# A change to a kernel

A Trainium2 kernel in raw Bass. Each change is traced through the code before it is run; then its result is given, and at the end why.

## The inputs

From the reference program:

~~~python
kernel_name = 'mk_macaron_d1_jaxref_r8_b58ce0'
_drawn_inputs = setup_inputs
def setup_inputs(seed: int=0):
    np.random.seed(seed)
    _w = jnp.asarray
    def _L0_attn_setup():
        import jax, jax.numpy as jnp
        import numpy as np
        D_MODEL, N_HEADS, N_KV, HEAD_DIM, D_LAT = (128, 8, 2, 128, 32)
        N_REP = N_HEADS // N_KV
        B, T = (2, 256)
        key = jax.random.key(seed)
        ks = jax.random.split(key, 8)
        s = lambda fan_in: 1.0 / np.sqrt(fan_in)
        return {'x': jax.random.normal(ks[0], (B, T, D_MODEL), jnp.float32), 'wq': jax.random.normal(ks[1], (D_MODEL, N_HEADS * HEAD_DIM), jnp.float32) * s(D_MODEL), 'wk_down': jax.random.normal(ks[2], (D_MODEL, N_KV * D_LAT), jnp.float32) * s(D_MODEL), 'wv_down': jax.random.normal(ks[3], (D_MODEL, N_KV * D_LAT), jnp.float32) * s(D_MODEL), 'wk_up': jax.random.normal(ks[4], (D_LAT, HEAD_DIM), jnp.float32) * s(D_LAT), 'wv_up': jax.random.normal(ks[5], (D_LAT, HEAD_DIM), jnp.float32) * s(D_LAT), 'wo': jax.random.normal(ks[6], (N_HEADS * HEAD_DIM, D_MODEL), jnp.float32) * s(N_HEADS * HEAD_DIM)}
    _L0_attn_in = _L0_attn_setup()
    def _L0_ffn_setup():
        import jax, jax.numpy as jnp
        import numpy as np
        TOP_K = 2
        EPS = 1e-10
        key = jax.random.key(seed)
        k1, k2, k3, k4 = jax.random.split(key, 4)
        B, S, H, E = (4, 256, 128, 8)
        tokens = jax.random.normal(k1, (B, S, H), dtype=jnp.float32)
        router_w = jax.random.normal(k2, (E, H), dtype=jnp.float32) * (1.0 / np.sqrt(H))
        router_b = jax.random.normal(k3, (E,), dtype=jnp.float32) * 0.01
        expert_weights = jax.random.normal(k4, (E, H, H), dtype=jnp.float32) * (1.0 / np.sqrt(H))
        return {'tokens': tokens, 'router_w': router_w, 'router_b': router_b, 'expert_weights': expert_weights}
    _L0_ffn_in = _L0_ffn_setup()
    _d = {'L0_attn_x': _L0_attn_in['x'], 'L0_attn_wq': _L0_attn_in['wq'], 'L0_attn_wk_down': _L0_attn_in['wk_down'], 'L0_attn_wv_down': _L0_attn_in['wv_down'], 'L0_attn_wk_up': _L0_attn_in['wk_up'], 'L0_attn_wv_up': _L0_attn_in['wv_up'], 'L0_attn_wo': _L0_attn_in['wo'], 'L0_ffn_router_w': _L0_ffn_in['router_w'], 'L0_ffn_router_b': _L0_ffn_in['router_b'], 'L0_ffn_expert_weights': _L0_ffn_in['expert_weights']}
    _x0 = _d['L0_attn_x']
    _d['L0_attn_x'] = jax.random.normal(jax.random.fold_in(jax.random.key(seed), 1), (4, 1024, 128), dtype=_x0.dtype)
    del _x0
    return _d
def setup_inputs(seed=0):
    import zlib
    import numpy as np
    out = dict(_drawn_inputs(seed))
    spreads = {}
    factors = {}
    for name, (base, spread) in spreads.items():
        noise = np.random.default_rng([zlib.crc32(name.encode()), seed]).standard_normal(out[name].shape)
        drawn = base * np.exp(spread * noise) if base else spread * noise
        out[name] = jnp.asarray(drawn.astype(out[name].dtype))
    for name, factor in factors.items():
        out[name] = (out[name] * factor).astype(out[name].dtype)
    return out
~~~

## The kernel

This version passes the check below. Parts that the changes do not touch are left out, as marked.

~~~python
from contextlib import ExitStack
import concourse.bass as bass
from concourse import mybir
F32 = mybir.dt.float32
F32R = mybir.dt.float32r
BF16 = mybir.dt.bfloat16
FP16 = mybir.dt.float16
ALU = mybir.AluOpType
ACT = mybir.ActivationFunctionType
AX = mybir.AxisListType
NB, T, D = 4, 1024, 128
P = 128
NT = T // P
CH = 512
NC = T // CH
TC = CH // P
NE = 8
NH, NKV, DL = 8, 2, 32
NR = NH // NKV
NU = NH * NC
SCALE = float(D) ** -0.5
# ... lines 22 to 24 left out
MROW = 3 * DL
KROWS = MROW + 2
VCOLS = 3 * DL + 1
BLOCKS = [(c, j) for c in range(NC) for j in range(TC * (c + 1))]
MBLOCKS = [(i, k) for i in range(NT) for k in range(i // TC + 1)]
NBL = len(BLOCKS)
NS = NH * NBL
GS = NS // NKV
# ... lines 33 to 37 left out
NP = 8
NST = 2
MX, ST, OB, FB = 0, 2, 4, 5
NFB = 3
# ... lines 42 to 44 left out
LOAD = 4
FRONT = 8
BACK = FRONT + 34
STACK_1 = 3
VALUES_1 = STACK_1 + PV_LAG
POWER = 4
# ... lines 51 to 54 left out
LOGITS = 14
ROUTE = 16
PICK = 3
ROUTE_SLOTS = 4
Y_BACK = 73
# ... lines 60 to 66 stand in the diff
N_DMA = 16
JOBS = 2 * NT
CONST_STEPS = 9
def last_block(u):
    h, c = divmod(u, NC)
# ... lines 72 to 90 left out
for _m in range(NS):
    if _m % NBL == MAX_LEAD - NBL - ROW_LEAD:
        ENTRIES.append(("row", _m // NBL - 1))
    ENTRIES.append(("block", _m))
ENTRY = {e: n for n, e in enumerate(ENTRIES)}
assert len(ENTRIES) % 2 == 0
def at(k, s):
# ... lines 98 to 103 stand in the diff
def timeline(engine, slot, front, join, back):
    for s in range(CUT, CUT + NS):
        front(0, s)
    def run(k, lo, hi):
        for s in range(lo, hi):
# ... lines 109 to 116 left out
    run(0, -MAX_LEAD, CUT + NS)
    with engine.Fori(1, NB - 1) as k:
        run(k, CUT, CUT + NS)
    run(NB - 1, CUT, CUT + NS)
    for s in range(CUT, CUT + NS):
# ... lines 122 to 124 left out
def macaron(nc, x, wq, wk_down, wv_down, wk_up, wv_up, wo, router_w, router_b, experts, out):
    ctx = ExitStack()
    with ctx:
        def sb(name, shape, dt=F32):
            return ctx.enter_context(nc.sbuf_tensor(name, shape, dt))
        def sem(name):
            return ctx.enter_context(nc.semaphore(name))
        def sems(name, n):
            return [sem(f"{name}{i}") for i in range(n)]
        bank = [ctx.enter_context(nc.psum_tensor(f"bank{i}", [P, CH], F32)) for i in range(8)]
        ident = sb("ident", [P, P])
# ... lines 136 to 140 left out
        wq_sb = sb("wq_sb", [P, NH, D])
        wk_up_sb = sb("wk_up_sb", [DL, D])
        wv_up_sb = sb("wv_up_sb", [DL, D])
        wo_sb = sb("wo_sb", [P, NH, D])
        down_sb = sb("down_sb", [P, 2 * NKV * DL])
        rw_sb = sb("rw_sb", [NE, D])
        rb_sb = sb("rb_sb", [P, NE])
        we_sb = sb("we_sb", [P, NE * D])
        wqT = sb("wqT", [P, NH * D])
        upT = sb("upT", [P, 2 * DL])
        aq_hi = sb("aq_hi", [P, NH * DL], F32R)
        aq_lo = sb("aq_lo", [P, NH * DL], F32R)
        down_hi = sb("down_hi", [P, 2 * NKV * DL], F32R)
        down_lo = sb("down_lo", [P, 2 * NKV * DL], F32R)
        we_hi = sb("we_hi", [P, NE * D], F32R)
        we_lo = sb("we_lo", [P, NE * D], F32R)
        rw_hi = sb("rw_hi", [P, NE], F32R)
        rw_lo = sb("rw_lo", [P, NE], F32R)
        wo_lat = sb("wo_lat", [P, NKV, D])
        x0 = sb("x0", [P, NT, D])
        x1 = sb("x1", [P, NT, D])
        x1_kept = sb("x1_kept", [P, NT, D])
        x2 = sb("x2", [P, NT, D])
        x3 = sb("x3", [P, NT, D])
# ... lines 165 to 170 left out
        xn = sb("xn", [P, NT, D])
        xT_hi = sb("xT_hi", [P, 2, T], F32R)
        xT_lo = sb("xT_lo", [P, 2, T], F32R)
        g_l = sb("g_l", [P, NT, NE])
        g_s = sb("g_s", [P, NT, NE])
        g_e = sb("g_e", [P, NT, NE])
        g_k = sb("g_k", [P, NT, NE])
        g_1 = sb("g_1", [P, NT, NE])
# ... lines 179 to 186 stand in the diff
        k_hi = sb("k_hi", [NKV * DL, T], F32R)
        k_lo = sb("k_lo", [NKV * DL, T], F32R)
        q_stack = sb("q_stack", [KROWS, NH, T], F32R)
        k_stack = sb("k_stack", [KROWS, NKV, T], F32R)
        v_lat = sb("v_lat", [P, NT, NKV, DL])
        v_parts = sb("v_parts", [P, NT, NKV, VCOLS + 1], BF16)
        v_rest = sb("v_rest", [P, NT, DL])
        m_part = sb("m_part", [P, NH, 2, NT])
        m_fin = sb("m_fin", [P, NH, NT])
        mT = sb("mT", [NT, NH, P])
        mT_hi = sb("mT_hi", [NT, NH, P], F32R)
        mT_lo = sb("mT_lo", [NT, NH, P], F32R)
        prob = sb("prob", [P, NP, CH])
        prob_lo = sb("prob_lo", [P, NP, CH], FP16)
        o_sum = sb("o_sum", [P, 2, TC, DL])
# ... lines 202 to 208 stand in the diff
        prep_act = sem("prep_act")
        prep_dve = sem("prep_dve")
        x_loaded = sem("x_loaded")
        bn_done = sems("bn_done", 3)
        stat_step = sems("stat_step", 3)
        rstd_step = sems("rstd_step", 3)
        xn_ready = sems("xn_ready", 3)
        xT_psum = sems("xT_psum", 3)
        xhi_ready = sems("xhi_ready", 3)
        xlo_ready = sems("xlo_ready", 3)
        logits_done = sems("logits_done", 2)
# ... lines 220 to 227 stand in the diff
        kept = sem("kept")
        q_done = sem("q_done")
        k_done = sem("k_done")
        v_done = sem("v_done")
        qhi_ready = sem("qhi_ready")
        qlo_ready = sem("qlo_ready")
        khi_ready = sem("khi_ready")
        klo_ready = sem("klo_ready")
        v_ready = sem("v_ready")
        v_step = sems("v_step", NKV)
        stacked = sems("stacked", NH)
        mx_done = sem("mx_done")
        mx_red = sem("mx_red")
        m_merged = sem("m_merged")
        mT_psum = sem("mT_psum")
        mT_ready = sem("mT_ready")
        mlo_ready = sem("mlo_ready")
        m_row = sems("m_row", 2)
        st_done = sem("st_done")
        p_ready = sem("p_ready")
        split_done = {True: sem("split_pool"), False: sem("split_dve")}
        pv_done = sem("pv_done")
        norm_step = sem("norm_step")
        yT_psum = sem("yT_psum")
        yT_ready = sem("yT_ready")
        attn_done = sem("attn_done")
        x2_ready = sem("x2_ready")
        CREDIT = 1
        def per_expert(ap):
            return ap.unsqueeze(2).to_broadcast([P, NT, NE])
        def upper_half(s, w):
            return prob[:, s % NP, :].bitcast(BF16)[:, 1:2 * w:2]
        def cols(c):
            return slice(c * CH, (c + 1) * CH)
        def others_tiles(b, f):
            if f == 0:
                return (b - 2) * NT + CREDIT
            return min(b + 3, NB) * NT if isinstance(b, int) else (b + 3) * NT
# ... lines 266 to 287 stand in the diff
                                 part[rows, :].bitcast(F32)).then_inc(stacked[g * NR], N_DMA)
                for r in range(NR):
                    rows = slice(r * DL, (r + 1) * DL)
                    for n, part in enumerate((q_hi, q_lo, q_hi)):
                        sp.dma_start(q_stack[n * DL:(n + 1) * DL, g * NR + r, :].bitcast(F32),
                                     part[rows, g, :].bitcast(F32)).then_inc(stacked[g * NR + r], N_DMA)
            def slot(k, s):
                b, ls = at(k, s + ROW_LEAD)
                if ls % NBL == 0 and real(b):
                    h = ls // NBL
                    sp.wait_ge(mlo_ready, b * NH + h + 1)
                    for n, part in enumerate((mT_hi, mT_lo)):
                        sp.dma_start(q_stack[MROW + n:MROW + n + 1, h, :].bitcast(F32),
                                     part[:, h, :].bitcast(F32)).then_inc(m_row[h % 2], N_DMA)
                b, ls = at(k, s)
                if real(b):
                    if ls == STACK_1:
                        stack(b, 1)
                    if ls == KEEP:
                        need(sp, x2_ready, b * NC)
# ... lines 308 to 318 stand in the diff
                pass
            def back(b, s):
                if s == BACK + Y[1] + job_slot(JOBS - 1) + PICK + 1:
                    tokens = out[bass.ds(b, 1)].rearrange("o (t p) d -> p (o t) d", p=P)
                    sp.wait_ge(tile_done[1], (b + 1) * NT + CREDIT)
                    sp.dma_start(tokens, x3[:])\
                        .then_inc(stored, N_DMA)
            timeline(sp, slot, front, join, back)
            sp.wait_ge(stored, NB * N_DMA + CREDIT)
        @block.gpsimd
        def _(pool):
            steps = [0]
            def step(ins):
                ins.then_inc(const_step, 1)
                steps[0] += 1
                pool.wait_ge(const_step, steps[0])
# ... lines 335 to 337 left out
            step(nc.gpsimd.memset(ident[:], 0.0))
            select(ident[:], 0, [[-1, P]], 1)
# ... lines 340 to 346 left out
            assert steps[0] == CONST_STEPS
            def norm_power(b, l):
# ... lines 349 to 351 left out
                nc.gpsimd.tensor_tensor(shift[:, l], neg_mean[:, l], rstd[:, l], ALU.mult).then_inc(rstd_step[l], 1)
            def finish_tile(b, f, t, dst):
                if t == 0:
                    if f == 1:
# ... lines 356 to 371 stand in the diff
                if j is not None and j % 2:
                    finish_tile(b, f, j // 2, dst)
            def slot(k, s):
                b, ls = at(k, s + ROW_LEAD)
                if ls % NBL == 0 and real(b):
                    h = ls // NBL
                    pool.wait_ge(mT_ready, b * 2 * NH + 2 * h + 2)
# ... lines 379 to 381 left out
                if real(b) and on_pool(ls):
                    w = CH - offset(ls)
                    pool.wait_ge(p_ready, b * NS + ls + 1)
                    nc.gpsimd.tensor_tensor(prob_lo[:, ls % NP, 0:w], prob[:, ls % NP, 0:w],
                                            upper_half(ls, w), ALU.subtract).then_inc(split_done[True], 1)
            def front(b, s):
                if s == FRONT + POWER:
                    norm_power(b, 0)
                if s == LN1 + POWER:
                    norm_power(b, 1)
                expert_piece(b, 0, s - FRONT - Y[0], x1)
            def join(b, s):
                pass
            def back(b, s):
                if s == BACK + POWER:
                    norm_power(b, 2)
                expert_piece(b, 1, s - BACK - Y[1], x3)
            timeline(pool, slot, front, join, back)
        @block.scalar
# ... lines 401 to 419 stand in the diff
                    if l == 0:
                        need(act, xT_psum[1], b * NC)
                    elif l == 1:
                        act.wait_ge(xT_psum[0], (b + 1) * NC)
                        need(act, xT_psum[2], (b - 1) * NC)
                    else:
                        act.wait_ge(xT_psum[0], min(b + 3, NB) * NC if isinstance(b, int) else (b + 3) * NC)
                        act.wait_ge(xT_psum[1], min(b + 2, NB) * NC if isinstance(b, int) else (b + 2) * NC)
                for t in range(2 * n, 2 * n + 2):
                    nc.scalar.activation(xn[:, t, :], src[:, t, :], ACT.Identity, bias=shift[:, l, t:t + 1],
                                         scale=rstd[:, l, t:t + 1]).then_inc(xn_ready[l], 1)
            def high_part(b, l, c):
                if c == 0:
                    if l == 0:
                        need(act, v_done, b)
# ... lines 435 to 439 left out
                copy(xT_hi[:, l // 2, cols(c)], bank[FB + c][:]).then_inc(xhi_ready[l], 1)
            def norm_piece(b, l, src, n):
                if 0 <= n - XN < NT // 2:
                    normalise(b, l, src, n - XN)
                if n in (XT, XT + XT_STEP):
# ... lines 445 to 451 stand in the diff
                    act.wait_ge(gate_step[f], (b + 1) * GATE_STEPS)
                    need(act, tile_done[1 - f], others_tiles(b, f))
                if t < 2:
                    need(act, tile_done[f], b * NT + f * CREDIT)
                else:
# ... lines 457 to 464 stand in the diff
                nc.scalar.activation(g_e[:], g_s[:], ACT.Exp).then_inc(gate_exp[f], 1)
            def slot(k, s):
                b, ls = at(k, s + ROW_LEAD)
                if ls % NBL == 0 and real(b):
                    h = ls // NBL
                    act.wait_ge(mT_psum, b * NH + h + 1)
                    src = bank[MX + ENTRY["row", h if h < NH - 1 else -1] % 2][0:NT, 0:P]
                    copy(mT[:, h, :], src).then_inc(mT_ready, 1)
                    copy(mT_hi[:, h, :], src).then_inc(mT_ready, 1)
                b, ls = at(k, s)
                if real(b):
                    w = CH - offset(ls)
                    act.wait_ge(st_done, b * NS + ls + 1)
                    need(act, pv_done, b * NS + ls - NP + 1)
                    nc.scalar.activation(prob[:, ls % NP, 0:w], bank[ST + ls % NST][:, 0:w], ACT.Exp,
                                         scale=SCALE).then_inc(p_ready, 1)
            def front(b, s):
# ... lines 482 to 487 stand in the diff
                    for h in range(NH):
                        need(act, stacked[h], b * N_DMA * (6 if h % NR == 0 else 3))
                    for c in range(NC):
                        act.wait_ge(k_done, b * NC + c + 1)
                        copy(k_hi[:, cols(c)], bank[FB + c][0:NKV * DL, :]).then_inc(khi_ready, 1)
                if 1 <= s - PROJ <= NKV * NC:
                    n = s - PROJ - 1
                    g, c = divmod(n, NC)
                    act.wait_ge(q_done, b * NKV * NC + n + 1)
                    copy(q_hi[:, g, cols(c)], bank[FB + (n + 2) % NFB][:]).then_inc(qhi_ready, 1)
                if s == PROJ + NKV * NC + 1:
                    act.wait_ge(v_done, b + 1)
                    need(act, v_step[1], b * 4)
                    copy(v_lat[:].rearrange("p t g l -> p (t g l)"), bank[FB][:]).then_inc(v_ready, 1)
            def join(b, s):
                n = s - JOIN
                if 0 <= n < NKV * NC:
                    g, c = divmod(n, NC)
                    act.wait_ge(yT_psum, b * NKV * NC + n + 1)
                    copy(yT[:, g, cols(c)], bank[FB + n % NFB][:]).then_inc(yT_ready, 1)
# ... lines 508 to 514 left out
        def _(dve):
            V = nc.vector
            for e in range(NE):
                V.memset(rank[:, e:e + 1], float(NE - e)).then_inc(set_up, 1)
            V.memset(m_part[:], -3e38).then_inc(set_up, 1)
            V.memset(v_parts[:, :, :, VCOLS - 1:VCOLS], 1.0).then_inc(set_up, 1)
            V.memset(k_stack[MROW:KROWS, :, :].bitcast(F32), -1.0).then_inc(set_up, 1)
            V.memset(g_r[:, 0, :], 0.0).then_inc(y_done[1], CREDIT)
            V.memset(g_r[:, 1, :], 0.0).then_inc(tile_done[1], CREDIT)
# ... lines 524 to 537 stand in the diff
            dve.wait_ge(stored, CREDIT)
            def halves(l, src, tiles):
                for t in tiles:
                    V.bn_stats(stats[:, l, t, :], src[:, t, :]).then_inc(bn_done[l], 1)
            def statistics(b, l, lo, hi):
# ... lines 543 to 550 left out
                step(0, V.tensor_tensor, neg_mean[:, l], mean_e, mean_o, ALU.add)
                step(1, V.tensor_tensor, diff[:, l], mean_e, mean_o, ALU.subtract)
                step(2, V.tensor_tensor, diff[:, l], diff[:, l], diff[:, l], ALU.mult)
                step(3, V.tensor_tensor, var_eps[:, l], sq_e, sq_o, ALU.add)
                step(4, V.tensor_scalar, diff[:, l], diff[:, l], 0.25, LN_EPS, ALU.mult, ALU.add)
                step(5, V.scalar_tensor_tensor, out=var_eps[:, l], in0=var_eps[:, l], scalar=1.0 / D, in1=diff[:, l],
                     op0=ALU.mult, op1=ALU.add)
                step(6, V.tensor_scalar, neg_mean[:, l], neg_mean[:, l], -0.5, None, ALU.mult)
            def low_part(b, l, c):
                dve.wait_ge(xhi_ready[l], b * NC + c + 1)
                low(xT_lo[:, l // 2, cols(c)], bank[FB + c][:], xT_hi[:, l // 2, cols(c)]).then_inc(xlo_ready[l], 1)
# ... lines 562 to 574 left out
            def routing(b, f, lo, hi):
# ... lines 576 to 600 left out
                step(14, V.tensor_tensor, g_l[:], g_e[:], g_1[:], ALU.mult)
                step(15, V.reduce_sum, r[5], g_l[:], AX.X)
                step(16, V.scalar_tensor_tensor, out=r[4], in0=r[4], scalar=EPS, in1=r[5],
                     op0=ALU.mult, op1=ALU.add)
                step(17, V.reciprocal, r[4], r[4])
                step(18, V.tensor_tensor, r[5], r[5], r[4], ALU.mult)
                step(19, V.tensor_scalar, r[6], r[5], EPS, 2.0, ALU.max, ALU.mult)
                step(20, V.reciprocal, r[6], r[6])
                step(21, V.tensor_scalar, r[7], r[5], EPS, 1.0, ALU.mult, ALU.add)
                step(22, V.tensor_tensor, r[7], r[7], r[6], ALU.mult)
                step(23, V.tensor_tensor, r[7], r[7], r[4], ALU.mult)
                step(24, V.tensor_tensor, gate[:, f], g_l[:], per_expert(r[7]), ALU.mult)
            def combine(b, f, j, src):
                t = j // 2
                if t == 0:
                    dve.wait_ge(gate_step[f], (b + 1) * GATE_STEPS)
                    need(dve, tile_done[1 - f], others_tiles(b, f))
                if t < 2:
                    need(dve, tile_done[f], b * NT + f * CREDIT)
# ... lines 620 to 640 stand in the diff
                    dve.wait_ge(tile_done[0], b * NT + j // 2 + 1)
                    halves(1, dst, [j // 2])
            def slot(k, s):
                b, ls = at(k, s - NORM_LAG)
                if real(b) and ls in UNIT_ENDS:
                    u = UNIT_ENDS[ls]
                    h, c = divmod(u, NC)
                    dve.wait_ge(pv_done, b * NS + ls + 1)
                    o = bank[OB][:, 0:TC * VCOLS].rearrange("p (t v) -> p t v", t=TC)
                    V.reciprocal(rden[:, u % 2, :], o[:, :, 3 * DL]).then_inc(norm_step, 1)
                    V.tensor_reduce(out=o_sum[:, u % 2], in_=o[:, :, 0:3 * DL].rearrange("p t (n l) -> p t l n", n=3),
                                    op=ALU.add, axis=AX.X).then_inc(norm_step, 1)
                    dve.wait_ge(norm_step, b * 3 * NU + 3 * u + 2)
                    if u == 0:
                        need(dve, yT_psum, b * NKV * NC)
                    V.tensor_tensor(y_lat[:, c * TC:(c + 1) * TC, h, :], o_sum[:, u % 2],
                                    rden[:, u % 2, :].unsqueeze(2).to_broadcast([P, TC, DL]), ALU.mult)\
                        .then_inc(norm_step, 1)
                b, ls = at(k, s + MAX_LEAD - 1)
                if real(b) and ls % NBL == NBL - 1:
                    h = ls // NBL
                    dve.wait_ge(mx_red, b * NS + ls + 1)
# ... lines 663 to 665 left out
                if real(b):
                    h, (i, kc) = ls // NBL, MBLOCKS[ls % NBL]
                    w = min(CH, (i + 1) * P - kc * CH)
                    dve.wait_ge(mx_done, b * NS + ls + 1)
                    V.reduce_max(m_part[:, h, kc, i:i + 1], bank[MX + ENTRY["block", ls] % 2][:, 0:w], AX.X).then_inc(mx_red, 1)
                b, ls = at(k, s)
                if real(b) and not on_pool(ls):
                    w = CH - offset(ls)
                    dve.wait_ge(p_ready, b * NS + ls + 1)
# ... lines 675 to 678 left out
            def value_parts(b, g):
                part = [v_parts[:, :, g, n * DL:(n + 1) * DL] for n in range(3)]
                if g == 0:
                    dve.wait_ge(v_ready, b + 1)
                need(dve, pv_done, (b - 1) * NS + (g + 1) * GS)
# ... lines 684 to 689 left out
                V.tensor_tensor(part[2], v_rest[:], part[1], ALU.subtract).then_inc(v_step[g], 1)
            def route_slice(b, f, n):
                per = -(-GATE_STEPS // ROUTE_SLOTS)
                routing(b, f, n * per, min(GATE_STEPS, (n + 1) * per))
            def front(b, s):
# ... lines 695 to 702 stand in the diff
                    for c in range(NC):
                        dve.wait_ge(khi_ready, b * NC + c + 1)
                        low(k_lo[:, cols(c)], bank[FB + c][0:NKV * DL, :], k_hi[:, cols(c)]).then_inc(klo_ready, 1)
                if 2 <= s - PROJ <= NKV * NC + 1:
# ... lines 707 to 714 stand in the diff
                if 0 <= c < NC:
                    dve.wait_ge(attn_done, b * NC + c + 1)
                    if c == 0:
                        dve.wait_ge(kept, (b + 1) * N_DMA)
                    tiles = slice(c * TC, (c + 1) * TC)
                    V.tensor_tensor(x2[:, tiles, :], bank[FB + c + 1][:].rearrange("p (t d) -> p t d", t=TC),
                                    x1_kept[:, tiles, :], ALU.add).then_inc(x2_ready, 1)
# ... lines 722 to 724 left out
                norm_piece(b, 2, x2, s - BACK)
                if 0 <= s - BACK - ROUTE < ROUTE_SLOTS:
                    route_slice(b, 1, s - BACK - ROUTE)
                expert_piece(b, 1, s - BACK - Y[1], x2, x3)
            timeline(dve, slot, front, join, back)
# ... lines 730 to 757 stand in the diff
            def transposes(b, l, c):
                if l == 0 and c == 0:
                    need(pe, v_ready, b)
                    need(pe, qlo_ready, b * NKV * NC)
                    need(pe, x2_ready, (b - 1) * NC)
                if l == 1 and c == 0:
                    need(pe, gate_step[1], (b - 2) * GATE_STEPS + 1)
                if l == 2 and c == 0:
                    layer_read(0, min(b + 3, NB) if isinstance(b, int) else b + 3)
                    pe.wait_ge(x2_ready, (b + 1) * NC)
                pe.wait_ge(xn_ready[l], b * NT + (c + 1) * TC)
                for i in range(TC):
                    last = nc.tensor.transpose(bank[FB + c][:, i * P:(i + 1) * P], xn[:, c * TC + i, :], ident[:])
                last.then_inc(xT_psum[l], 1)
            def three(dst, lhs, rhs):
                mm(dst, lhs[0], rhs[0], start=True, stop=False)
                mm(dst, lhs[0], rhs[1], start=False, stop=False)
                return mm(dst, lhs[1], rhs[0], start=False, stop=True)
            def both(hi, lo, *at):
                return hi[at], lo[at]
            def x_part(f, t):
                return both(xT_hi, xT_lo, slice(None), f, slice(t * P, (t + 1) * P))
            def router(b, f, l):
                pe.wait_ge(xlo_ready[l], (b + 1) * NC)
                for t in range(NT):
                    last = three(bank[FB][:, t * NE:(t + 1) * NE], x_part(f, t), (rw_hi[:], rw_lo[:]))
                last.then_inc(logits_done[f], 1)
            def expert_products(b, f, j):
# ... lines 786 to 792 stand in the diff
                    if f == 1:
                        batches = min(b + 3, NB) if isinstance(b, int) else b + 3
                        pe.wait_ge(v_ready, batches)
                        pe.wait_ge(qlo_ready, batches * NKV * NC)
                three(bank[FB + j % NFB][:], x_part(f, t), both(we_hi, we_lo, slice(None), cols(half)))\
                    .then_inc(y_done[f], 1)
            def bank_of(b, entry):
# ... lines 800 to 802 left out
                if what == "block":
                    need(pe, mx_red, before * NS + i + 1)
                else:
                    need(pe, mT_ready, (before * NH + i + 1) * 2)
                return bank[MX + n % 2]
            def maximum(b, ls):
# ... lines 809 to 811 left out
                if ls % NBL == 0:
                    pe.wait_ge(stacked[h], (b + 1) * N_DMA * (6 if h % NR == 0 else 3))
                into = bank_of(b, ("block", ls))
                last = mm(into[:, 0:w], q_stack[0:MROW, h, i * P:(i + 1) * P],
                          k_stack[0:MROW, h // NR, kc * CH:kc * CH + w], start=True, stop=not diagonal)
                if diagonal:
                    last = mm(into[:, w - P:w], ident_b[:], mask_qk[:], start=False, stop=True)
                last.then_inc(mx_done, 1)
            def scores(b, ls):
                h, (c, j) = ls // NBL, BLOCKS[ls % NBL]
# ... lines 822 to 827 stand in the diff
                if diagonal(ls):
                    last = mm(bank[ST + ls % NST][:, 0:P], ident_b[:], mask_kq[:], start=False, stop=True)
                last.then_inc(st_done, 1)
            def values(b, ls):
# ... lines 832 to 835 left out
                if ls % GS == 0:
                    pe.wait_ge(v_step[ls // GS], (b + 1) * 4)
                mine = on_pool(ls)
                pe.wait_ge(split_done[mine], b * splits(NS - 1, mine) + splits(ls, mine))
                if first:
                    need(pe, norm_step, (b * NU + h * NC + c) * 3)
                v = v_parts[:, j, h // NR, 0:VCOLS]
                hi = upper_half(ls, w)
                for n, i in enumerate(range(off // P, TC)):
                    acc = bank[OB][:, i * VCOLS:(i + 1) * VCOLS]
                    mm(acc, hi[:, n * P:(n + 1) * P], v, start=first and i == 0, stop=False, skip_group_check=True)
                    last = mm(acc, prob_lo[:, ls % NP, n * P:(n + 1) * P], v, start=False,
                              stop=final and i == TC - 1, skip_group_check=True)
                last.then_inc(pv_done, 1)
            def slot(k, s):
                b, ls = at(k, s + ROW_LEAD)
                if ls % NBL == 0 and real(b):
                    h = ls // NBL
                    pe.wait_ge(m_merged, b * NH + h + 1)
                    if h < NH - 1:
                        into = bank_of(b, ("row", h))
                    elif isinstance(b, int) and b == NB - 1:
# ... lines 858 to 860 left out
                    nc.tensor.transpose(into[0:NT, 0:P], m_fin[:, h, :], ident[:]).then_inc(mT_psum, 1)
# ... lines 862 to 870 left out
                        values(b, ls)
            def norm_piece(b, l, n):
                if n in (XT, XT + XT_STEP):
                    transposes(b, l, (n - XT) // XT_STEP)
# ... lines 875 to 886 stand in the diff
                              both(xT_hi, xT_lo, slice(None), 0, cols(c))).then_inc(k_done, 1)
                if 1 <= s - PROJ <= NKV * NC:
                    n = s - PROJ - 1
                    g, c = divmod(n, NC)
                    if n in (1, 2):
                        pe.wait_ge(klo_ready, b * NC + n)
                    elif n == 3:
                        pe.wait_ge(qlo_ready, b * NKV * NC + 1)
                    three(bank[FB + (n + 2) % NFB][:], both(aq_hi, aq_lo, slice(None), slice(g * P, (g + 1) * P)),
                          both(xT_hi, xT_lo, slice(None), 0, cols(c))).then_inc(q_done, 1)
                if s == PROJ + NKV * NC + 1:
                    pe.wait_ge(qlo_ready, b * NKV * NC + 2)
                    for t in range(NT):
                        last = three(bank[FB][:, t * nk:(t + 1) * nk], x_part(0, t), (down_hi[:, nk:], down_lo[:, nk:]))
                    last.then_inc(v_done, 1)
            def join(b, s):
                n = s - JOIN
                if n == 0:
                    pe.wait_ge(norm_step, (b + 1) * NU * 3)
                    need(pe, tile_done[1], b * NT + CREDIT)
                    pe.wait_ge(v_ready, min(b + 2, NB) if isinstance(b, int) else b + 2)
                    pe.wait_ge(qlo_ready, (min(b + 2, NB) if isinstance(b, int) else b + 2) * NKV * NC)
                if 0 <= n < NKV * NC:
# ... lines 910 to 912 left out
                    for i in range(TC):
                        last = nc.tensor.transpose(bank[FB + n % NFB][:, i * P:(i + 1) * P],
                                                   y_lat[:, c * TC + i, g * NR:(g + 1) * NR, :]
                                                   .rearrange("p r l -> p (r l)"), ident[:])
                    last.then_inc(yT_psum, 1)
                if n == NKV * NC:
                    pe.wait_ge(yT_ready, (b + 1) * NKV * NC)
                    for c in range(NC):
                        for i in range(TC):
                            t = c * TC + i
                            for g in range(NKV):
                                last = mm(bank[FB + c + 1][:, i * D:(i + 1) * D], yT[:, g, t * P:(t + 1) * P],
                                          wo_lat[:, g, :], start=g == 0, stop=g == NKV - 1)
                        last.then_inc(attn_done, 1)
# ... lines 927 to 949 left out
~~~

## The check

Each version is built for the chip and then run in the instruction-level simulator with its race detector on. The run must end, and the outputs must be finite and agree with the reference within bounds. A version can fail by a data race, a semaphore race, a deadlock, NaN or inf, wrong values, a read of memory that it has not written, or a refusal by the build. The simulator fills memory that was never written with NaN and refuses most reads of bytes that still belong to an earlier tile.

## Change 1, to the kernel above

~~~diff
--- before.py
+++ after.py
@@ -60,7 +60,8 @@
 Y = [18, Y_BACK - BACK]
 LN1 = FRONT + Y[0] + 25
 PROJ = LN1 + XT + XT_STEP + 3
-STACK_0 = PROJ + 7
+STACK_0 = PROJ + 4
+VALUES_0 = PROJ + 7
 HALF = NE // 2
 STAT_STEPS = 7
 GATE_STEPS = 25
@@ -98,6 +99,8 @@
     return k + s // NS if s // NS else k, s % NS
 def real(b):
     return not isinstance(b, int) or 0 <= b < NB
+def is_first(b):
+    return isinstance(b, int) and b == 0
 def need(engine, semaphore, value):
     if not isinstance(value, int) or value > 0:
         engine.wait_ge(semaphore, value)
@@ -179,8 +182,8 @@
         g_2 = sb("g_2", [P, NT, NE])
         g_r = sb("g_r", [P, 8, NT])
         gate = sb("gate", [P, 2, NT, NE])
-        dve_sum = sb("dve_sum", [P, 2, 2, D])
-        scaled = sb("scaled", [P, 2, 2, 2, D])
+        scaled = sb("scaled", [P, 2, HALF, D])
+        dve_sum = sb("dve_sum", [P, 2, 3, D])
         pair_sum = sb("pair_sum", [P, 2, 2, D])
         q_hi = sb("q_hi", [P, NKV, T], F32R)
         q_lo = sb("q_lo", [P, NKV, T], F32R)
@@ -202,7 +205,11 @@
         rden = sb("rden", [P, 2, TC])
         y_lat = sb("y_lat", [P, NT, NH, DL])
         yT = sb("yT", [P, NKV, T])
-        w_loaded = sem("w_loaded")
+        small_loaded = sem("small_loaded")
+        we_loaded = sem("we_loaded")
+        rb_loaded = sem("rb_loaded")
+        wq_loaded = sem("wq_loaded")
+        wo_loaded = sem("wo_loaded")
         const_step = sem("const_step")
         set_up = sem("set_up")
         prep_pe = sem("prep_pe")
@@ -220,8 +227,8 @@
         gate_step = sems("gate_step", 2)
         gate_exp = sems("gate_exp", 2)
         y_done = sems("y_done", 2)
+        act_picked = sems("act_picked", 2)
         dve_picked = sems("dve_picked", 2)
-        act_picked = sems("act_picked", 2)
         pair_step = sems("pair_step", 2)
         tile_done = sems("tile_done", 2)
         stored = sem("stored")
@@ -266,22 +273,26 @@
         block = ctx.enter_context(nc.Block())
         @block.sync
         def _(sp):
-            sp.dma_start(wk_up_sb[:], wk_up).then_inc(w_loaded, N_DMA)
-            sp.dma_start(wv_up_sb[:], wv_up).then_inc(w_loaded, N_DMA)
-            sp.dma_start(rw_sb[:], router_w).then_inc(w_loaded, N_DMA)
-            sp.dma_start(rb_sb[:], router_b.unsqueeze(0).to_broadcast([P, NE])).then_inc(w_loaded, N_DMA)
-            sp.dma_start(wq_sb[:], wq.rearrange("m (h d) -> m h d", h=NH)).then_inc(w_loaded, N_DMA)
+            def load(b):
+                tokens = x[bass.ds(b, 1)].rearrange("o (t p) d -> p (o t) d", p=P)
+                need(sp, tile_done[0], b * NT)
+                sp.dma_start(x0[:], tokens).then_inc(x_loaded, N_DMA)
+            load(0)
+            sp.dma_start(rw_sb[:], router_w).then_inc(small_loaded, N_DMA)
+            sp.dma_start(wk_up_sb[:], wk_up).then_inc(small_loaded, N_DMA)
+            sp.dma_start(wv_up_sb[:], wv_up).then_inc(small_loaded, N_DMA)
+            sp.dma_start(down_sb[:, 0:NKV * DL], wk_down).then_inc(small_loaded, N_DMA)
+            sp.dma_start(down_sb[:, NKV * DL:], wv_down).then_inc(small_loaded, N_DMA)
             sp.dma_start(we_sb[:].rearrange("h (e d) -> h e d", e=NE),
-                         experts.rearrange("e h d -> h e d")).then_inc(w_loaded, N_DMA)
-            sp.dma_start(down_sb[:, 0:NKV * DL], wk_down).then_inc(w_loaded, N_DMA)
-            sp.dma_start(down_sb[:, NKV * DL:], wv_down).then_inc(w_loaded, N_DMA)
-            sp.dma_start(wo_sb[:], wo.rearrange("(h d) n -> d h n", h=NH)).then_inc(w_loaded, N_DMA)
+                         experts.rearrange("e h d -> h e d")).then_inc(we_loaded, N_DMA)
+            sp.dma_start(rb_sb[:], router_b.unsqueeze(0).to_broadcast([P, NE])).then_inc(rb_loaded, N_DMA)
+            sp.dma_start(wq_sb[:], wq.rearrange("m (h d) -> m h d", h=NH)).then_inc(wq_loaded, N_DMA)
+            sp.dma_start(wo_sb[:], wo.rearrange("(h d) n -> d h n", h=NH)).then_inc(wo_loaded, N_DMA)
             def stack(b, g):
-                need(sp, st_done, (b - 1) * NS + (g + 1) * GS)
-                need(sp, mx_done, (b - 1) * NS + (g + 1) * GS)
                 if g == 0:
-                    sp.wait_ge(klo_ready, b * NC + NC)
-                    sp.wait_ge(qlo_ready, b * NKV * NC + NKV * NC)
+                    sp.wait_ge(qlo_ready, b * NKV * NC + NC)
+                else:
+                    sp.wait_ge(st_done, b * NS + 1)
                 rows = slice(g * DL, (g + 1) * DL)
                 for n, part in enumerate((k_hi, k_hi, k_lo)):
                     sp.dma_start(k_stack[n * DL:(n + 1) * DL, g, :].bitcast(F32),
@@ -308,11 +319,8 @@
                         sp.wait_ge(tile_done[0], (b + 1) * NT)
                         sp.dma_start(x1_kept[:], x1[:]).then_inc(kept, N_DMA)
             def front(b, s):
-                if s == LOAD:
-                    tokens = x[bass.ds(b, 1)].rearrange("o (t p) d -> p (o t) d", p=P)
-                    need(sp, tile_done[0], b * NT)
-                    sp.dma_start(x0[:], tokens)\
-                        .then_inc(x_loaded, N_DMA)
+                if s == LOAD and not is_first(b):
+                    load(b)
                 if s == STACK_0:
                     stack(b, 0)
             def join(b, s):
@@ -356,16 +364,15 @@
                         pool.wait_ge(stored, b * N_DMA + CREDIT)
                     else:
                         need(pool, kept, b * N_DMA)
-                both = pair_sum[:, t % 2]
+                pair = pair_sum[:, t % 2]
                 step = b * 2 * NT + 2 * t
-                pool.wait_ge(act_picked[f], (b * NT + t + 1) * HALF)
-                nc.gpsimd.tensor_tensor(both, scaled[:, t % 2, 0], scaled[:, t % 2, 1], ALU.add)\
+                pool.wait_ge(dve_picked[f], (b * NT + t + 1) * HALF)
+                nc.gpsimd.tensor_tensor(pair, dve_sum[:, t % 2, 1:3], scaled[:, t % 2, 2:4], ALU.add)\
                     .then_inc(pair_step[f], 1)
-                pool.wait_ge(dve_picked[f], (b * NT + t + 1) * HALF)
                 pool.wait_ge(pair_step[f], step + 1)
-                nc.gpsimd.tensor_tensor(both, both, dve_sum[:, t % 2], ALU.add).then_inc(pair_step[f], 1)
+                nc.gpsimd.tensor_tensor(pair[:, 0], pair[:, 0], pair[:, 1], ALU.add).then_inc(pair_step[f], 1)
                 pool.wait_ge(pair_step[f], step + 2)
-                nc.gpsimd.tensor_tensor(dst[:, t, :], pair_sum[:, t % 2, 0], pair_sum[:, t % 2, 1], ALU.add)\
+                nc.gpsimd.tensor_tensor(dst[:, t, :], pair[:, 0], dve_sum[:, t % 2, 0], ALU.add)\
                     .then_inc(tile_done[f], 1)
             def expert_piece(b, f, n, dst):
                 j = JOB_AT.get(n - PICK)
@@ -401,19 +408,22 @@
         def _(act):
             def copy(dst, src):
                 return nc.scalar.activation(dst, src, ACT.Copy)
-            act.wait_ge(w_loaded, 9 * N_DMA)
-            copy(we_hi[:], we_sb[:]).then_inc(prep_act, 1)
-            copy(down_hi[:], down_sb[:]).then_inc(prep_act, 1)
-            act.wait_ge(prep_pe, 1)
-            copy(upT[:], bank[0][:, 0:2 * DL]).then_inc(prep_act, 1)
-            copy(rw_hi[:], bank[0][:, 2 * DL:2 * DL + NE]).then_inc(prep_act, 1)
-            for n in range(2):
-                act.wait_ge(prep_pe, 2 + n)
-                copy(wqT[:, cols(n)], bank[1 + n][:]).then_inc(prep_act, 1)
-            act.wait_ge(prep_pe, 4)
-            copy(aq_hi[:], bank[3][:, 0:NH * DL]).then_inc(prep_act, 1)
-            act.wait_ge(prep_pe, 5)
-            copy(wo_lat[:].rearrange("p g n -> p (g n)"), bank[4][:, 0:NKV * D]).then_inc(prep_act, 1)
+            def prepare_first():
+                act.wait_ge(prep_pe, 1)
+                copy(upT[:], bank[0][:, 0:2 * DL]).then_inc(prep_act, 1)
+                copy(rw_hi[:], bank[0][:, 2 * DL:2 * DL + NE]).then_inc(prep_act, 1)
+                copy(down_hi[:], down_sb[:]).then_inc(prep_act, 1)
+                act.wait_ge(we_loaded, N_DMA)
+                copy(we_hi[:], we_sb[:]).then_inc(prep_act, 1)
+            def prepare_rest():
+                for n in range(2):
+                    act.wait_ge(prep_pe, 2 + n)
+                    copy(wqT[:, cols(n)], bank[1 + n][:]).then_inc(prep_act, 1)
+                act.wait_ge(prep_pe, 4)
+                copy(aq_hi[:], bank[3][:, 0:NH * DL]).then_inc(prep_act, 1)
+                act.wait_ge(prep_pe, 5)
+                copy(wo_lat[:].rearrange("p g n -> p (g n)"), bank[4][:, 0:NKV * D]).then_inc(prep_act, 1)
+            prepare_first()
             def normalise(b, l, src, n):
                 if n == 0:
                     act.wait_ge(rstd_step[l], b * 2 + 2)
@@ -445,7 +455,7 @@
                     high_part(b, l, (n - XT) // XT_STEP)
             def expert_piece(b, f, n):
                 j = JOB_AT.get(n - PICK)
-                if j is None or j % 2 == 0:
+                if j is None or j % 2:
                     return
                 t = j // 2
                 if t == 0:
@@ -457,8 +467,8 @@
                     act.wait_ge(tile_done[f], b * NT + t - 1 + f * CREDIT)
                 act.wait_ge(y_done[f], b * JOBS + j + 1 + f * CREDIT)
                 for i in range(HALF):
-                    nc.scalar.activation(scaled[:, t % 2, i // 2, i % 2, :], bank[FB + j % NFB][:, i * D:(i + 1) * D],
-                                         ACT.Copy, scale=gate[:, f, t, HALF + i:HALF + i + 1])\
+                    nc.scalar.activation(scaled[:, t % 2, i, :], bank[FB + j % NFB][:, i * D:(i + 1) * D],
+                                         ACT.Copy, scale=gate[:, f, t, i:i + 1])\
                         .then_inc(act_picked[f], 1)
             def gate_exponent(b, f):
                 act.wait_ge(gate_step[f], b * GATE_STEPS + 3)
@@ -482,6 +492,8 @@
                 norm_piece(b, 0, x0, s - FRONT)
                 if s == FRONT + ROUTE:
                     gate_exponent(b, 0)
+                    if is_first(b):
+                        prepare_rest()
                 expert_piece(b, 0, s - FRONT - Y[0])
                 norm_piece(b, 1, x1, s - LN1)
                 if s == PROJ:
@@ -524,14 +536,17 @@
             V.memset(g_r[:, 2, :], 0.0).then_inc(stored, CREDIT)
             def low(dst, src, hi):
                 return V.tensor_tensor(dst, src, hi.bitcast(F32), ALU.subtract)
-            dve.wait_ge(prep_act, 1)
-            low(we_lo[:], we_sb[:], we_hi[:]).then_inc(prep_dve, 1)
-            dve.wait_ge(prep_act, 2)
-            low(down_lo[:], down_sb[:], down_hi[:]).then_inc(prep_dve, 1)
-            dve.wait_ge(prep_act, 4)
-            low(rw_lo[:], bank[0][:, 2 * DL:2 * DL + NE], rw_hi[:]).then_inc(prep_dve, 1)
-            dve.wait_ge(prep_act, 7)
-            low(aq_lo[:], bank[3][:, 0:NH * DL], aq_hi[:]).then_inc(prep_dve, 1)
+            def prepare_first():
+                dve.wait_ge(prep_act, 2)
+                low(rw_lo[:], bank[0][:, 2 * DL:2 * DL + NE], rw_hi[:]).then_inc(prep_dve, 1)
+                dve.wait_ge(prep_act, 3)
+                low(down_lo[:], down_sb[:], down_hi[:]).then_inc(prep_dve, 1)
+                dve.wait_ge(prep_act, 4)
+                low(we_lo[:], we_sb[:], we_hi[:]).then_inc(prep_dve, 1)
+                dve.wait_ge(rb_loaded, N_DMA)
+            def prepare_rest():
+                dve.wait_ge(prep_act, 7)
+                low(aq_lo[:], bank[3][:, 0:NH * DL], aq_hi[:]).then_inc(prep_dve, 1)
             dve.wait_ge(set_up, NE + 3)
             dve.wait_ge(tile_done[1], CREDIT)
             dve.wait_ge(y_done[1], CREDIT)
@@ -620,21 +635,19 @@
                 else:
                     dve.wait_ge(tile_done[f], b * NT + t - 1 + f * CREDIT)
                 dve.wait_ge(y_done[f], b * JOBS + j + 1 + f * CREDIT)
+                sums = [dve_sum[:, t % 2, i, :] for i in range(3)]
+                addends = [src[:, t, :], scaled[:, t % 2, 0, :], scaled[:, t % 2, 1, :], sums[0]]
                 for e in range(HALF):
-                    y = bank[FB + j % NFB][:, e * D:(e + 1) * D]
-                    w = gate[:, f, t, e:e + 1]
-                    acc = dve_sum[:, t % 2, e % 2, :]
-                    if e >= 2:
-                        dve.wait_ge(dve_picked[f], (b * NT + t) * HALF + e - 1)
                     if e == 1:
-                        ins = V.tensor_scalar(acc, y, w, None, ALU.mult)
-                    else:
-                        ins = V.scalar_tensor_tensor(out=acc, in0=y, scalar=w, in1=acc if e else src[:, t, :],
-                                                     op0=ALU.mult, op1=ALU.add)
-                    ins.then_inc(dve_picked[f], 1)
+                        dve.wait_ge(act_picked[f], (b * NT + t + 1) * HALF)
+                    if e == HALF - 1:
+                        dve.wait_ge(dve_picked[f], (b * NT + t) * HALF + 1)
+                    V.scalar_tensor_tensor(out=sums[e % 3], in0=bank[FB + j % NFB][:, e * D:(e + 1) * D],
+                                           scalar=gate[:, f, t, HALF + e:HALF + e + 1], in1=addends[e],
+                                           op0=ALU.mult, op1=ALU.add).then_inc(dve_picked[f], 1)
             def expert_piece(b, f, n, src, dst):
                 j = JOB_AT.get(n - PICK)
-                if j is not None and j % 2 == 0:
+                if j is not None and j % 2:
                     combine(b, f, j, src)
                 j = JOB_AT.get(n - PICK - 2)
                 if j is not None and j % 2 and f == 0:
@@ -695,8 +708,12 @@
                 if s == FRONT:
                     dve.wait_ge(x_loaded, (b + 1) * N_DMA)
                 norm_piece(b, 0, x0, s - FRONT)
+                if is_first(b) and s == FRONT + POWER:
+                    prepare_first()
                 if 0 <= s - FRONT - ROUTE < ROUTE_SLOTS:
                     route_slice(b, 0, s - FRONT - ROUTE)
+                if is_first(b) and s == LN1 + POWER:
+                    prepare_rest()
                 expert_piece(b, 0, s - FRONT - Y[0], x0, x1)
                 norm_piece(b, 1, x1, s - LN1)
                 if s == PROJ + 1:
@@ -707,8 +724,10 @@
                     n = s - PROJ - 2
                     g, c = divmod(n, NC)
                     dve.wait_ge(qhi_ready, b * NKV * NC + n + 1)
+                    if n == NC - 1:
+                        need(dve, st_done, (b - 1) * NS + GS)
                     low(q_lo[:, g, cols(c)], bank[FB + (n + 2) % NFB][:], q_hi[:, g, cols(c)]).then_inc(qlo_ready, 1)
-                if s == STACK_0:
+                if s == VALUES_0:
                     value_parts(b, 0)
             def join(b, s):
                 c = s - JOIN - NKV * NC - 1
@@ -730,28 +749,32 @@
         @block.tensor
         def _(pe):
             mm = nc.tensor.matmul
-            pe.wait_ge(const_step, CONST_STEPS)
-            pe.wait_ge(w_loaded, 9 * N_DMA)
-            nc.tensor.transpose(bank[0][:, 0:DL], wk_up_sb[:], ident[0:DL, 0:DL])
-            nc.tensor.transpose(bank[0][:, DL:2 * DL], wv_up_sb[:], ident[0:DL, 0:DL])
-            nc.tensor.transpose(bank[0][:, 2 * DL:2 * DL + NE], rw_sb[:], ident[0:NE, 0:NE]).then_inc(prep_pe, 1)
-            for n in range(2):
-                for i in range(NH // 2):
-                    last = nc.tensor.transpose(bank[1 + n][:, i * P:(i + 1) * P], wq_sb[:, n * NH // 2 + i, :],
-                                               ident[:])
+            def prepare_first():
+                pe.wait_ge(const_step, CONST_STEPS)
+                pe.wait_ge(small_loaded, 5 * N_DMA)
+                nc.tensor.transpose(bank[0][:, 0:DL], wk_up_sb[:], ident[0:DL, 0:DL])
+                nc.tensor.transpose(bank[0][:, DL:2 * DL], wv_up_sb[:], ident[0:DL, 0:DL])
+                nc.tensor.transpose(bank[0][:, 2 * DL:2 * DL + NE], rw_sb[:], ident[0:NE, 0:NE])\
+                    .then_inc(prep_pe, 1)
+            def prepare_rest():
+                pe.wait_ge(wq_loaded, N_DMA)
+                for n in range(2):
+                    for i in range(NH // 2):
+                        last = nc.tensor.transpose(bank[1 + n][:, i * P:(i + 1) * P], wq_sb[:, n * NH // 2 + i, :],
+                                                   ident[:])
+                    last.then_inc(prep_pe, 1)
+                pe.wait_ge(prep_act, 6)
+                for h in range(NH):
+                    last = mm(bank[3][:, h * DL:(h + 1) * DL], wqT[:, h * D:(h + 1) * D], upT[:, 0:DL],
+                              start=True, stop=True)
                 last.then_inc(prep_pe, 1)
-            pe.wait_ge(prep_act, 6)
-            for h in range(NH):
-                last = mm(bank[3][:, h * DL:(h + 1) * DL], wqT[:, h * D:(h + 1) * D], upT[:, 0:DL],
-                          start=True, stop=True)
-            last.then_inc(prep_pe, 1)
-            for h in range(NH):
-                g, r = divmod(h, NR)
-                last = mm(bank[4][r * DL:(r + 1) * DL, g * D:(g + 1) * D], upT[:, DL:2 * DL], wo_sb[:, h, :],
-                          start=True, stop=True)
-            last.then_inc(prep_pe, 1)
-            pe.wait_ge(prep_act, 8)
-            pe.wait_ge(prep_dve, 4)
+                pe.wait_ge(wo_loaded, N_DMA)
+                for h in range(NH):
+                    g, r = divmod(h, NR)
+                    last = mm(bank[4][r * DL:(r + 1) * DL, g * D:(g + 1) * D], upT[:, DL:2 * DL], wo_sb[:, h, :],
+                              start=True, stop=True)
+                last.then_inc(prep_pe, 1)
+            prepare_first()
             def layer_read(f, batches):
                 need(pe, dve_picked[f], batches * NT * HALF)
                 need(pe, act_picked[f], batches * NT * HALF)
@@ -786,7 +809,7 @@
                 t, half = divmod(j, 2)
                 if j >= NFB:
                     t, half = divmod(j - NFB, 2)
-                    pe.wait_ge(act_picked[f] if half else dve_picked[f], (b * NT + t + 1) * HALF)
+                    pe.wait_ge(dve_picked[f] if half else act_picked[f], (b * NT + t + 1) * HALF)
                     t, half = divmod(j, 2)
                 elif j == 0:
                     pe.wait_ge(gate_step[f], b * GATE_STEPS + 1)
@@ -822,6 +845,8 @@
                 off = offset(ls)
                 if ls % NBL == 0:
                     pe.wait_ge(m_row[h % 2], (b * NH // 2 + h // 2 + 1) * 2 * N_DMA)
+                    if h == 0:
+                        pe.wait_ge(qlo_ready, (b + 1) * NKV * NC)
                 need(pe, p_ready, b * NS + ls - NST + 1)
                 last = mm(bank[ST + ls % NST][:, 0:CH - off], k_stack[:, h // NR, j * P:(j + 1) * P],
                           q_stack[:, h, c * CH + off:(c + 1) * CH], start=True, stop=not diagonal(ls))
@@ -875,12 +900,19 @@
             def front(b, s):
                 norm_piece(b, 0, s - FRONT)
                 if s == FRONT + LOGITS:
+                    if is_first(b):
+                        pe.wait_ge(prep_dve, 3)
                     router(b, 0, 0)
+                    if is_first(b):
+                        prepare_rest()
                 if s - FRONT - Y[0] in JOB_AT:
                     expert_products(b, 0, JOB_AT[s - FRONT - Y[0]])
                 norm_piece(b, 1, s - LN1)
                 nk = NKV * DL
                 if s == PROJ:
+                    if is_first(b):
+                        pe.wait_ge(prep_act, 8)
+                        pe.wait_ge(prep_dve, 4)
                     pe.wait_ge(xlo_ready[1], (b + 1) * NC)
                     for c in range(NC):
                         three(bank[FB + c][0:nk, :], (down_hi[:, 0:nk], down_lo[:, 0:nk]),
~~~

### Trace

1. Hunks in order.
- Constants: STACK_0 becomes PROJ+4; VALUES_0 = PROJ+7 is new.
- `is_first` is new.
- `scaled` becomes [P,2,4,D], `dve_sum` [P,2,3,D].
- `w_loaded` splits into small, we, rb, wq and wo semaphores; `act_picked` changes place only.
- SP: `load(0)` comes first, DMAs are regrouped, `stack` has new waits, LOAD is skipped for the first batch.
- Pool: three adds are rearranged in `finish_tile`.
- ACT: prep is split in two; ACT takes even jobs and experts 0 to 3.
- DVE: prep is split; `combine` takes odd jobs and experts 4 to 7; q_lo gains an st_done wait; `value_parts(b, 0)` moves to VALUES_0.
- PE: prep is split, the `expert_products` reader is swapped, waits are added in `scores`, LOGITS and PROJ.

2. Space. `scaled` stays at 4096 bytes per partition; `dve_sum` goes from 2048 to 3072. Printed tensors, in bytes:
- ident 512, weights and their copies 31072, running 31584;
- five x tensors 20480, running 52064;
- xn and xT 20480, running 72544;
- g_* and gate 2304, running 74848;
- scaled, dve_sum and pair_sum 9216, running 84064;
- q_hi to k_lo 24576, q_stack 32768, k_stack 8192, running 149600;
- v_lat, v_parts, v_rest 6208, m_part and m_fin 768, three mT 12288, running 168864;
- prob and prob_lo 24576, o_sum and rden 1056, y_lat and yT 16384, running 210880.

Unseen declarations include stats, five [P,3,NT] tensors, ident_b, two masks and rank. With six-value stats and bf16 masks they are about 576+480+768+32 = 1856, so 212736. The SBUF page of the Trainium skill gives 224 less 16 KiB, that is 212992. The sum fits narrowly, but the unseen lines decide that; a small build risk remains.

3. Are the weights loaded before each first read? `small_loaded` counts five DMAs (rw, wk_up, wv_up, two down) and PE waits `5 * N_DMA`, the full count. ACT reads down_sb after `prep_pe` 1, which follows that wait. we_sb is read after `we_loaded`; DVE reads it after `prep_act` 4. wq_sb and wo_sb are read by PE only, after their own waits. rb_sb belongs to routing on DVE, which waits `rb_loaded` at FRONT+POWER = 12, before ROUTE at 24. All are covered.

4. The prep counts. ACT increments: upT 1, rw_hi 2, down_hi 3, we_hi 4, wqT 5 and 6, aq_hi 7, wo_lat 8. DVE: rw_lo after 2, down_lo after 3, we_lo after 4, aq_lo after 7. PE: 1, then 2 and 3, then 4 after `prep_act` 6, then 5. The router needs rw and waits `prep_dve` 3; experts at slot 26 need we_hi and we_lo, and 3 covers them. The projection needs aq and down and waits 8 and 4. The numbers match the new order.

5. Could the split prep deadlock? PE: prepare_first, transposes, router at 22, then prepare_rest. ACT: prepare_first, normalise, then `gate_exponent` at 24, which needs gate_step 3, which needs logits from the router already issued. ACT then copies wqT, which frees PE from `prep_act` 6. DVE needs `prep_act` 4 at slot 12, supplied by ACT before its front begins, with no DVE input. DVE's `prepare_rest` at 55 needs 7, and PE needs `prep_dve` 4 only at PROJ, later than 55. No cycle.

6. PSUM banks in prep. Prep uses banks 0 to 4 while the front uses 5 to 7 (FB = 5). Bank 0: ACT reads twice, and DVE reads only after `prep_act` 2, so the two engines do not meet there. Bank 3: DVE follows ACT's copy by 7. Banks 0 to 4 are reused by attention after PE's PROJ waits `prep_act` 8 and `prep_dve` 4, which include every reader.

7. Expert jobs, tile 0. Job 0 goes to ACT: scaled[0, 0..3] = gate e times y. Job 1 goes to DVE: e=0 gives src + y4 in sums[0]; e=1 waits act_picked 4 and gives scaled[0]+y5 in sums[1]; e=2 gives scaled[1]+y6 in sums[2]; e=3 waits dve_picked 1 and adds y7 into sums[0], with `addends[3]` = sums[0]. Pool waits dve_picked 4, adds sums[1:3] to scaled[2:4], folds the pair, and adds sums[0]. That holds src and all eight experts once. Pool's missing act_picked wait is carried by DVE's e=1 wait. Shapes [P,2,D] agree.

8. Slot reuse. At t=2 both ACT and DVE wait tile_done 1, so tile 0's Pool reads, and through dve_picked the DVE reads of `scaled`, are over. At t=7 the wait is 6, meaning tile 5, the same parity. Across layers, t=0 occurs at job 0 on ACT and job 1 on DVE, so `others_tiles` still runs on both.

9. Bank reuse: job 3 replaces job 0; `divmod(0, 2)` gives half 0, so PE waits act_picked, and ACT reads even jobs. Job 4 replaces job 1 and waits dve_picked. Job 15 replaces 12, half 0, tile 6, count 7*4. Correct. The cycle ACT 2t+2, tile t-1, DVE job 2t-1 only goes backward, so it ends.

10. `stack(b, 0)` drops its klo, st and mx waits. It waits qlo_ready 4b+2: n = 0 and 1, both g = 0. DVE waits `st_done, (b - 1) * NS + GS` ahead of n = 1, so the old group-0 stack has been read by scores; maxima were issued earlier on PE, and the TensorE page says MATMULs complete in program order. k_hi and q_hi follow from DVE's own waits. Is k_lo complete for c = 1? PE waits klo 1 before n = 1, covering c = 0; the second half is carried by DVE's queue, where both k_lo writes precede q_lo. The PSUM page calls VectorE's queue strict FIFO and the vector page holds the next op until the pipe empties, so the later q_lo increment follows it. A detector that refuses this would object; some doubt stays.

11. `stack(b, 1)` waits st_done bNS+1. That score follows all 96 of batch b-1, so the old group-1 stack is free. PE issued it after `qlo_ready, (b + 1) * NKV * NC`, so q_lo for g = 1 exists, and PE's n = 2 wait on klo 2 covers k_lo. Does the score need group 1? It is head 0, needing stacked[0] and m_row[0]; SP issues the latter before slot STACK_1. Head 4's maxima come later. It closes.

12. Does the DVE st_done wait hang? With NS = 96 and GS = 48, front(b) at PROJ+3, past slot 51, runs beside the slots of b-1, where score 47 is already issued. For b = 0 the value is negative and `need` skips it. ACT's overwrite of k_hi and q_hi still waits every `stacked`.

13. Token load. `load(0)` runs once; front skips LOAD only for integer 0, so x_loaded still reaches 16(b+1). `value_parts(b, 0)` keeps its old slot PROJ+7 and its v_ready wait.

14. Weighing: no printed line gives a missing wait, a wrong sum or a cycle. The riskiest new access is the stack DMA's read of k_lo, closed by `sp.wait_ge(qlo_ready, b * NKV * NC + NC)` together with DVE's FIFO order. The narrow SBUF margin is the next risk. A pass is the forecast.

Verdict before the run: it passes the check (chance of passing: 83 in 100).

### Result

The version passed the check.

## Why change 1 passed

A near version failed with a data race:

~~~text
RaceCondition: Single-core race (core 0)
READ(scaled) without proper synchronization with prior op WRITE(scaled) which is Activation instruction #22, but this READ is only synchronized with Activation instructions through #21.
Prior Instruction I-1611 : ACT Activation out=[dt.float32@scaled_set+256:[[1024, 128], [1, 128]]] in=[dt.float32@bank5_set+256:[[512, 128], [1, 128]], 0, dt.float32@gate_set+2:[[128, 128], [1, 1]], 0] func=ActivationFunctionType.Copy  update:S[act_picked0]++1
[cut]
~~~

From that version to this one:

~~~diff
--- before.py
+++ after.py
@@ -636,8 +636,9 @@
                     dve.wait_ge(tile_done[f], b * NT + t - 1 + f * CREDIT)
                 dve.wait_ge(y_done[f], b * JOBS + j + 1 + f * CREDIT)
-                dve.wait_ge(act_picked[f], (b * NT + t) * HALF + 2)
                 sums = [dve_sum[:, t % 2, i, :] for i in range(3)]
                 addends = [src[:, t, :], scaled[:, t % 2, 0, :], scaled[:, t % 2, 1, :], sums[0]]
                 for e in range(HALF):
+                    if e == 1:
+                        dve.wait_ge(act_picked[f], (b * NT + t + 1) * HALF)
                     if e == HALF - 1:
                         dve.wait_ge(dve_picked[f], (b * NT + t) * HALF + 1)
~~~

The change makes Pool read two `scaled` slots without waiting on ACT itself. `finish_tile` drops `act_picked` and keeps `pool.wait_ge(dve_picked[f], (b * NT + t + 1) * HALF)` before adding `scaled[:, t % 2, 2:4]`. DVE reads only slots 0 and 1, so its own operands need just two ACT increments; Pool needs all four. DVE's `dve.wait_ge(act_picked[f], (b * NT + t + 1) * HALF)` at `e == 1` supplies them. Pool waits for all four picks of the tile, those from `e == 1` on being issued after that wait, so ACT's four copies precede Pool's first add.

The near version waited for `(b * NT + t) * HALF + 2`. For batch 0, tile 0 that is 2, against 4 now. Its message names the write at `scaled_set+256`, with scale `gate_set+2` and input `bank5_set+256`: slot 2, expert 2, tile 0, the third copy. The reader was synchronized only through Activation #21, one copy earlier. The message as cut does not name the reader; in the printed code only Pool's first add reads slot 2.

The rule comes from the code and the message: a forwarded wait must cover what the final reader reads. The kernel before the change was protected by Pool's own `pool.wait_ge(act_picked[f], (b * NT + t + 1) * HALF)`. Chip behaviour: not run.

The trace in hindsight. The forecast was right. Step 7 decided it: "Pool's missing act_picked wait is carried by DVE's e=1 wait", with count 4 for tile 0. Step 14 ranked the `k_lo` read as riskiest; the near run broke at `scaled`, which step 7 had closed. The printed part of step 2's space sum recounts to 210880 bytes, but its 1856 bytes of unseen tensors were a guess; the accepted build settles that it fits. Step 11's "Head 4's maxima come later" and step 12's slot alignment rest partly on left-out lines; the run ended without a hang. The detector accepted step 10's order; that settles nothing about the chip, where the vector page warns that the DRAIN is no data-visibility fence and that a next op that is not held starts earlier, so step 10's "holds the next op until the pipe empties" was too strong.

To carry over. When a reader's direct wait is replaced by one on an intermediate engine, check that the intermediate's wait covers every slot the final reader takes, not just those the intermediate reads itself.
